# A change to a kernel

A Trainium2 kernel in raw Bass. Each change is traced through the code before it is run; then its result is given, and at the end why.

## The reference

~~~python
import numpy as np
import jax
import jax.numpy as jnp
def _softmax(x, axis=-1):
    return jax.nn.softmax(x, axis=axis)
def _gelu(x):
    return jax.nn.gelu(x, approximate=True)
def _silu(x):
    return jax.nn.silu(x)
def _sigmoid(x):
    return jax.nn.sigmoid(x)
def _layernorm(x, axis=-1, eps=1e-05):
    m = jnp.mean(x, axis=axis, keepdims=True)
    v = jnp.var(x, axis=axis, keepdims=True)
    return (x - m) / jnp.sqrt(v + eps)
def _scatter_add(tgt, idx, src, axis=0):
    return tgt.at[idx].add(src)
def _segment_sum(src, seg, n):
    return jax.ops.segment_sum(src, seg, n)
kernel_name = 'mk_flamingo_gated_d1_seqx_r8_8587a5'
def setup_inputs(seed: int=0):
    np.random.seed(seed)
    _w = jnp.asarray
    def _rec_inputs():
        import jax
        import jax.numpy as jnp
        _rk = jax.random.key(seed)
        x = 0.0002417 + 0.9998 * jax.random.normal(jax.random.fold_in(_rk, 1), (16, 256, 128), jnp.float32)
        _lenS = 256 - jax.random.randint(jax.random.fold_in(_rk, 7), (16,), 0, max(1, 256 // 4) + 1, jnp.int32)
        _lenS2 = 1601 - jax.random.randint(jax.random.fold_in(_rk, 8), (16,), 0, max(1, 1601 // 4) + 1, jnp.int32)
        _ctx_1024P = jax.random.normal(jax.random.fold_in(_rk, 11), (16, 16, 128), jnp.float32)
        _ctx_1024c = jax.random.dirichlet(jax.random.fold_in(_rk, 511), 0.3 * jnp.ones((16,), jnp.float32), (16, 1601))
        _ctx_1024t = jnp.einsum('bsk,bkd->bsd', _ctx_1024c, _ctx_1024P)
        _ctx_1024t = _ctx_1024t * jax.lax.rsqrt(jnp.mean(jnp.square(_ctx_1024t)) + 1e-12) * 0.953939
        ctx_1024 = 7.22013e-05 + 1.00017 * (_ctx_1024t + 0.3 * jax.random.normal(jax.random.fold_in(_rk, 611), (16, 1601, 128), jnp.float32))
        _g = jax.random.normal(jax.random.fold_in(_rk, 9001), (2, 1), jnp.float32)
        _g = jnp.sign(_g) * jnp.maximum(jnp.abs(_g), 1.0) + (_g == 0) * 1.0
        g_xattn = _g[0]
        g_ffn = _g[1]
        return (x, ctx_1024, g_xattn, g_ffn)
    x, ctx_1024, g_xattn, g_ffn = _rec_inputs()
    def _L0_xattn_setup():
        import jax, jax.numpy as jnp
        import numpy as np
        D_MODEL = 128
        B, S = (4, 256)
        key = jax.random.key(seed)
        ks = jax.random.split(key, 10)
        s = 1.0 / np.sqrt(D_MODEL)
        return {'k': jax.random.normal(ks[0], (B, S, D_MODEL), jnp.float32), 'v': jax.random.normal(ks[1], (B, S, D_MODEL), jnp.float32), 'q': jax.random.normal(ks[2], (B, S, D_MODEL), jnp.float32), 'Wk': jax.random.normal(ks[3], (D_MODEL, D_MODEL), jnp.float32) * s, 'Wv': jax.random.normal(ks[4], (D_MODEL, D_MODEL), jnp.float32) * s, 'bv': jnp.zeros((D_MODEL,), jnp.float32), 'Wq': jax.random.normal(ks[5], (D_MODEL, D_MODEL), jnp.float32) * s, 'bq': jnp.zeros((D_MODEL,), jnp.float32), 'Wo': jax.random.normal(ks[6], (D_MODEL, D_MODEL), jnp.float32) * s, 'bo': jnp.zeros((D_MODEL,), jnp.float32)}
    _L0_xattn_all = _L0_xattn_setup()
    _L0_xattn_in = {k: v for k, v in _L0_xattn_all.items() if k in ('Wk', 'Wv', 'bv', 'Wq', 'bq', 'Wo', 'bo')}
    del _L0_xattn_all
    def _L0_ffn_setup():
        import jax, jax.numpy as jnp
        import numpy as np
        S, B, D, FF, E = (128, 2, 128, 256, 8)
        key = jax.random.key(seed)
        ks = jax.random.split(key, 8)
        s = 0.02
        return {'hidden_states': jax.random.normal(ks[0], (S, B, D), dtype=jnp.float32), 'router_w': jax.random.normal(ks[1], (E, D), dtype=jnp.float32) * s, 'expert_gate': jax.random.normal(ks[2], (E, D, FF), dtype=jnp.float32) * s, 'expert_up': jax.random.normal(ks[3], (E, D, FF), dtype=jnp.float32) * s, 'expert_down': jax.random.normal(ks[4], (E, FF, D), dtype=jnp.float32) * s, 'shared_gate': jax.random.normal(ks[5], (D, FF), dtype=jnp.float32) * s, 'shared_up': jax.random.normal(ks[6], (D, FF), dtype=jnp.float32) * s, 'shared_down': jax.random.normal(ks[7], (FF, D), dtype=jnp.float32) * s}
    _L0_ffn_all = _L0_ffn_setup()
    _L0_ffn_in = {k: v for k, v in _L0_ffn_all.items() if k in ('router_w', 'expert_gate', 'expert_up', 'expert_down', 'shared_gate', 'shared_up', 'shared_down')}
    del _L0_ffn_all
    return {'x': x, 'ctx_1024': ctx_1024, 'g_xattn': g_xattn, 'g_ffn': g_ffn, 'L0_xattn_Wk': _L0_xattn_in['Wk'], 'L0_xattn_Wv': _L0_xattn_in['Wv'], 'L0_xattn_bv': _L0_xattn_in['bv'], 'L0_xattn_Wq': _L0_xattn_in['Wq'], 'L0_xattn_bq': _L0_xattn_in['bq'], 'L0_xattn_Wo': _L0_xattn_in['Wo'], 'L0_xattn_bo': _L0_xattn_in['bo'], 'L0_ffn_router_w': _L0_ffn_in['router_w'], 'L0_ffn_expert_gate': _L0_ffn_in['expert_gate'], 'L0_ffn_expert_up': _L0_ffn_in['expert_up'], 'L0_ffn_expert_down': _L0_ffn_in['expert_down'], 'L0_ffn_shared_gate': _L0_ffn_in['shared_gate'], 'L0_ffn_shared_up': _L0_ffn_in['shared_up'], 'L0_ffn_shared_down': _L0_ffn_in['shared_down']}
def reference(x, ctx_1024, g_xattn, g_ffn, L0_xattn_Wk, L0_xattn_Wv, L0_xattn_bv, L0_xattn_Wq, L0_xattn_bq, L0_xattn_Wo, L0_xattn_bo, L0_ffn_router_w, L0_ffn_expert_gate, L0_ffn_expert_up, L0_ffn_expert_down, L0_ffn_shared_gate, L0_ffn_shared_up, L0_ffn_shared_down):
    import jax
    import jax.numpy as jnp
    def _L0_xattn_ref(k, v, q, Wk, Wv, bv, Wq, bq, Wo, bo):
        import jax, jax.numpy as jnp
        import numpy as np
        D_MODEL = 128
        B, S = (4, 256)
        kp = jnp.einsum('bsd,ed->bse', k, Wk)
        vp = jnp.einsum('bsd,ed->bse', v, Wv) + bv
        qp = jnp.einsum('bsd,ed->bse', q, Wq) + bq
        scale = 1.0 / jnp.sqrt(jnp.float32(kp.shape[-1]))
        scores = jnp.einsum('bqd,bkd->bqk', qp, kp) * scale
        probs = jax.nn.softmax(scores, axis=-1)
        ctx = jnp.einsum('bqk,bkd->bqd', probs, vp)
        return jnp.einsum('bqd,ed->bqe', ctx, Wo) + bo
    def _L0_ffn_ref(hidden_states, router_w, expert_gate, expert_up, expert_down, shared_gate, shared_up, shared_down):
        import jax, jax.numpy as jnp
        import numpy as np
        S, B, D, FF, E = (128, 2, 128, 256, 8)
        seq, bs, d = hidden_states.shape
        n_experts = expert_gate.shape[0]
        x = hidden_states.reshape(-1, d)
        logits = jnp.einsum('td,ed->te', x, router_w)
        top_logit = jnp.max(logits, axis=-1)
        top_idx = jnp.argmax(logits, axis=-1)
        score = jax.nn.sigmoid(top_logit)
        onehot = jax.nn.one_hot(top_idx, n_experts, dtype=x.dtype)
        xs = x * score[:, None]
        g = jnp.einsum('td,edf->etf', xs, expert_gate)
        u = jnp.einsum('td,edf->etf', xs, expert_up)
        h = jax.nn.silu(g) * u
        eo = jnp.einsum('etf,efd->etd', h, expert_down)
        moe_out = jnp.einsum('te,etd->td', onehot, eo)
        sh = jax.nn.silu(x @ shared_gate) * (x @ shared_up) @ shared_down
        return (moe_out + sh).reshape(seq, bs, d)
    x = x + jnp.tanh(g_xattn[0]) * _L0_xattn_ref(ctx_1024, ctx_1024, _layernorm(x, axis=-1), L0_xattn_Wk, L0_xattn_Wv, L0_xattn_bv, L0_xattn_Wq, L0_xattn_bq, L0_xattn_Wo, L0_xattn_bo)
    x = x + jnp.tanh(g_ffn[0]) * _L0_ffn_ref(_layernorm(x, axis=-1), L0_ffn_router_w, L0_ffn_expert_gate, L0_ffn_expert_up, L0_ffn_expert_down, L0_ffn_shared_gate, L0_ffn_shared_up, L0_ffn_shared_down)
    return x
_drawn_inputs = setup_inputs
def setup_inputs(seed=0):
    import zlib
    import numpy as np
    out = dict(_drawn_inputs(seed))
    spreads = {'L0_xattn_bv': (0.0, 0.1), 'L0_xattn_bq': (0.0, 0.431), 'L0_xattn_bo': (0.0, 0.1)}
    factors = {'L0_ffn_router_w': 8.0,
     'L0_ffn_expert_gate': 8.0,
     'L0_ffn_expert_up': 8.0,
     'L0_ffn_expert_down': 8.0,
     'L0_ffn_shared_gate': 8.0,
     'L0_ffn_shared_up': 7.941,
     'L0_ffn_shared_down': 7.992}
    for name, (base, spread) in spreads.items():
        noise = np.random.default_rng([zlib.crc32(name.encode()), seed]).standard_normal(out[name].shape)
        drawn = base * np.exp(spread * noise) if base else spread * noise
        out[name] = jnp.asarray(drawn.astype(out[name].dtype))
    for name, factor in factors.items():
        out[name] = (out[name] * factor).astype(out[name].dtype)
    return out
~~~

## The kernel

This version passes the check below. Parts that the changes do not touch are left out, as marked.

~~~python
import concourse.bass as bass
from concourse import mybir
from contextlib import ExitStack
F32 = mybir.dt.float32
F32R = mybir.dt.float32r
BF16 = mybir.dt.bfloat16
I32 = mybir.dt.int32
U32 = mybir.dt.uint32
ALU = mybir.AluOpType
ACT = mybir.ActivationFunctionType
AX = mybir.AxisListType
def flamingo_layer(nc, x, ctx_t, ctx_n, ctx_tail, weights, bias_row, expert_gu, expert_down, shared_gu, shared_down, out):
    B, D, NK = ctx_t.shape
    T = x.shape[1] // 128
    NT = B * T
    E = expert_down.shape[0]
    FF = expert_down.shape[1]
    FC = FF // 128
    BANK = 512
    KC = -(-NK // 128)
    KF = NK // 128
    KR = NK - KF * 128
    SB = -(-NK // BANK)
    NKP = NK + NK % 2
    HALF = KC // 2 * 128
# ... lines 26 to 42 left out
    token_y = nc.dram_tensor("token_y", ((NT + EMPTY) * 128, D), F32).ap()
    ctx = ExitStack()
    with ctx:
        def sb(name, shape, dt=F32):
            return ctx.enter_context(nc.sbuf_tensor(name, shape, dt))
        def pb(name, shape, dt=F32):
            return ctx.enter_context(nc.psum_tensor(name, shape, dt))
        X = sb("X", [128, B, T, D])
        ctx_raw = [sb(f"ctx_raw{i}", [128, NKP]) for i in range(2)]
        ctx_hi = [sb(f"ctx_hi{i}", [128, NKP], F32R) for i in range(2)]
        ctx_lo = [sb(f"ctx_lo{i}", [128, NKP], F32R) for i in range(2)]
# ... lines 54 to 65 left out
        w_in = sb("w_in", [128, 4 * D + E + 2])
        w_q, w_k, w_v, w_o = (w_in[:, n * D:(n + 1) * D] for n in range(4))
        w_router = w_in[:, 4 * D:4 * D + E]
        b_q, b_v = (w_in[:, 4 * D + E + n:4 * D + E + n + 1] for n in range(2))
        row_in = sb("row_in", [128, D + 2])
# ... lines 71 to 73 left out
        b_vo = sb("b_vo", [128, D])
# ... lines 75 to 80 stand in the diff
        powers = sb("powers", [128, 2, T])
# ... lines 82 to 87 left out
        mx = sb("mx", [128, 2, 2])
        neg_max = sb("neg_max", [128, 2])
        den = sb("den", [128, 2, T, 2])
        den_sum = sb("den_sum", [128, T])
# ... lines 92 to 102 left out
        first = sb("first", [128, T])
# ... lines 104 to 110 left out
        xs = [sb(f"xs{i}", [128, T, D + 1]) for i in range(2)]
        number_i = sb("number_i", [128, 2 * T], I32)
# ... lines 113 to 148 left out
        ps_gu = [ps_s[:, 0:BANK], ps_s[:, BANK:2 * BANK]]
# ... lines 150 to 156 stand in the diff
                 "query_done q_hi_ready q_lo_ready ctx_hi_ready ctx_lo_ready pv_done o_ready proj_done "
                 "den_part den_ready x_bias_ready x2_ready stats2_part stats2_ready "
                 "veps2_ready rstd2_ready xn2_ready xn2_turned xn2_new_ready xn2_hi_ready logits_done "
# ... lines 160 to 162 left out
        S = {n: ctx.enter_context(nc.semaphore(n)) for n in names}
        def ring(name, n):
            return [ctx.enter_context(nc.semaphore(f"{name}{i}")) for i in range(n)]
# ... lines 166 to 171 left out
        def wait(eng, name, count):
# ... lines 173 to 178 stand in the diff
            def alone(b):
                step(b, b // 2, b % 2, lambda k: 0 <= b + k < B)
            for b in range(5):
                alone(b)
            with eng.Fori(2, 2 + E // 2) as i:
                step(2 * i + 1, i, 1, lambda k: True)
                step(2 * i + 2, i + 1, 0, lambda k: True)
            for b in range(5 + E, B + behind):
                alone(b)
        SEGMENTS = [(0, EARLY, 0, False), (EARLY, NJ, 0, True), (EARLY + NJ, NT - EARLY, EARLY, False)]
        def starting(b):
            return type(b) is int and b == 0
        def splits(b):
            return type(b) is not int or b == 4
        def over_items(eng, base, count, step):
            def alone(m):
                step(m, m // DEPTH, m % DEPTH, lambda k: 0 <= m + k < count)
            first = 2 if base else 4
# ... lines 197 to 206 left out
        def close_region(eng, e, done):
            n = eng.value_load(count_i[0:1, e:e + 1], min_val=0, max_val=NT * 128)
            eng.dma_start(sorted_x[bass.ds(n + e * REGION * 128, 128), :], empty[:, e, :]).then_inc(S[done], 16)
# ... lines 210 to 230 stand in the diff
                settle(sp)
# ... lines 232 to 285 left out
        def _(pool):
            pool.memset(ident[:, :], 0.0).then_inc(S["const_ready"], 1)
            pool.memset(ones[:, :], 1.0).then_inc(S["const_ready"], 1)
            pool.memset(before[:, :], 1.0).then_inc(S["const_ready"], 1)
            pool.memset(powers[:, 0, :], -0.5).then_inc(S["const_ready"], 1)
            pool.memset(powers[:, 1, :], -1.0).then_inc(S["const_ready"], 1)
            pool.iota(rank_i[:, :, :], pattern=[[0, T], [-1, E]], base=E, channel_multiplier=0).then_inc(S["const_ready"], 1)
            pool.iota(slot_i[:, :, :], pattern=[[1, SLOTS], [0, 1]], base=0, channel_multiplier=0).then_inc(S["const_ready"], 1)
            pool.iota(region_i[:, :, :], pattern=[[0, T], [REGION * 128, E]], base=0, channel_multiplier=0).then_inc(S["matrix_ready"], 1)
            pool.iota(number_i[:, :], pattern=[[1, 2 * T]], base=0, channel_multiplier=NT).then_inc(S["const_ready"], 1)
            pool.iota(empty_i[:, :], pattern=[[128, EMPTY]], base=NT * 128, channel_multiplier=1).then_inc(S["const_ready"], 1)
            pool.wait_ge(S["const_ready"], 9)
            pool.affine_select(out=ident[:, :], in_=ident[:, :], compare_op=ALU.not_equal, fill=1.0, base=0,
                               pattern=[[-1, 128]], channel_multiplier=1).then_inc(S["matrix_ready"], 1)
            pool.affine_select(out=before[:, :], in_=before[:, :], compare_op=ALU.is_gt, fill=0.0, base=0,
                               pattern=[[1, 128]], channel_multiplier=-1).then_inc(S["matrix_ready"], 1)
# ... lines 302 to 307 left out
                pool.tensor_copy(empty[:, :, D:D + 1].rearrange("p n o -> p (n o)"), empty_i[:, :]).then_inc(S["numbered"], 1)
            def reciprocal_std(b, par):
                wait(pool, "stats_ready", b + 1)
                settle(pool)
                pool.tensor_scalar(mv[:, par, :, 1], mv[:, par, :, 1], EPS, None, ALU.add).then_inc(S["veps_ready"], 1)
                wait(pool, "veps_ready", b + 1)
                pool.tensor_tensor(rstd[:, par, :], mv[:, par, :, 1], powers[:, 0, :], ALU.pow).then_inc(S["rstd_ready"], 1)
            def reciprocal_std2(b, par):
                wait(pool, "stats2_ready", b + 1)
                settle(pool)
                pool.tensor_scalar(mv2[:, par, :, 1], mv2[:, par, :, 1], EPS, None, ALU.add).then_inc(S["veps2_ready"], 1)
                wait(pool, "veps2_ready", b + 1)
# ... lines 320 to 327 stand in the diff
                settle(pool)
                pool.tensor_tensor(w_gu_lo[:, cols], w_raw[par][:, :], w_gu_hi[:, cols].bitcast(F32),
                                   ALU.subtract).then_inc(S["w_lo_ready"], 1)
            def add_bias(b):
                wait(pool, "xn_ready", b + 1)
                settle(pool)
# ... lines 334 to 340 stand in the diff
                wait(pool, "score_part", b + 1)
                pool.tensor_tensor(score[:, :], e_top[:, par, :], powers[:, 1, :], ALU.pow).then_inc(S["score_ready"], 1)
                wait(pool, "score_ready", b + 1)
                wait(pool, scattered[par], 16 * T * half)
                if type(b) is not int or b >= 2:
                    wait(pool, "numbered", b + 2)
                    settle(pool)
                    pool.tensor_scalar(xs[par][:, :, D:D + 1], xs[par][:, :, D:D + 1], float(2 * T), None,
                                       ALU.add).then_inc(S["numbered"], 1)
# ... lines 350 to 355 stand in the diff
                settle(pool)
                for t in range(T):
# ... lines 358 to 371 stand in the diff
            number_rows()
            reciprocal_std(1, 1)
# ... lines 374 to 381 stand in the diff
            def scatter_result(j, group, k):
# ... lines 383 to 399 left out
        def _(act):
# ... lines 401 to 404 left out
            def keep_xn_t(b):
                wait(act, "xt_done", b + 1)
                wait(act, "query_done", b)
                act.activation(xn_t[:, :], ps_q[:, 0:T * 128], ACT.Copy).then_inc(S["xt_ready"], 1)
            def query_high(b, par):
                wait(act, "query_done", b + 1)
                wait(act, "scores_done", 2 * SB * (b - 1))
                act.activation(q_hi[par][:, :], ps_q[:, T * 128:], ACT.Identity, bias=c_qk[:, 0:1]).then_inc(S["q_hi_ready"], 1)
            def exponentials(b, par, t, parts):
                tile = T * b + t
                if 0 in parts:
                    wait(act, "neg_max_ready", tile + 1)
                    wait(act, "turned_done", 4 * (tile - 1))
                for k in parts:
                    lo, hi = ((0, HALF), (HALF, NK))[k]
                    act.activation(probs[t][:, lo:hi], ps_s[:, 2 * BANK * k:2 * BANK * k + hi - lo], ACT.Exp, bias=neg_max[:, t:t + 1],
                                   accum_out=den[:, par, t, k:k + 1]).then_inc(S["exp_done"], 1)
            def keep_turned(b, par, t, g):
                if t == 0:
                    wait(act, "pv_done", b - 1)
                wait(act, "turned_done", 4 * (T * b + t) + g + 1)
                act.activation(probs_t[par][:, 4 * g:4 * g + 4, t, :],
                               ps_t[0][:, :].rearrange("p (c q) -> p c q", c=4), ACT.Copy).then_inc(S["pt_act"], 1)
# ... lines 428 to 431 left out
            def keep_xn2(b):
                wait(act, "xn2_turned", b + 1)
                wait(act, "logits_done", b)
                act.activation(xn2_new[:, :], ps_q[:, 0:T * 128], ACT.Copy).then_inc(S["xn2_new_ready"], 1)
                act.activation(xn2_hi[:, bass.ds(T * b, T), :], ps_q[:, 0:T * 128].rearrange("p (t q) -> p t q", t=T),
                               ACT.Copy).then_inc(S["xn2_hi_ready"], 1)
            def exp_top(b, par):
                wait(act, "top_ready", b + 1)
                wait(act, "score_ready", b - 1)
                act.activation(e_top[:, par, :], top[:, par, :], ACT.Exp, scale=-1.0).then_inc(S["e_top_ready"], 1)
            def split_high(n, par, e):
                cols = bass.ds(e * 2 * FF, 2 * FF)
                wait(act, "w_gu_in", 16 * n + 16)
                settle(act)
                act.activation(w_gu_hi[:, cols], w_raw[par][:, :], ACT.Copy).then_inc(S["w_hi_ready"], 1)
# ... lines 447 to 493 stand in the diff
            for base, count, tile0, experts in SEGMENTS:
                def stage_high(m, j):
                    if type(m) is not int or m > 1:
                        wait(act, "gu_done", base + m - 1)
# ... lines 498 to 518 left out
        def _(dve):
# ... lines 520 to 523 left out
            def statistics(b, par):
# ... lines 525 to 535 left out
            def normalize(b, par):
                wait(dve, "rstd_ready", b + 1)
                wait(dve, "xt_done", b)
                for t in range(T):
                    last = dve.tensor_scalar(xn[:, t, :], X[:, b, t, :], mv[:, par, t, 0:1], rstd[:, par, t:t + 1],
                                             ALU.subtract, ALU.mult)
                last.then_inc(S["xn_ready"], 1)
            def keep_xn2_lo(b):
                wait(dve, "xn2_hi_ready", b + 1)
                settle(dve)
                dve.tensor_tensor(xn2_lo[:, bass.ds(T * b, T), :], xn2_new[:, :].rearrange("p (t q) -> p t q", t=T),
                                  xn2_hi[:, bass.ds(T * b, T), :].bitcast(F32), ALU.subtract).then_inc(S["xn2_lo_ready"], 1)
            def part_max(b, t, k):
                tile = T * b + t
                lo, hi = ((0, HALF), (HALF, NK))[k]
                wait(dve, "scores_done", SB * tile + 2 * k + 2)
# ... lines 552 to 558 stand in the diff
                wait(dve, "turned_done", 4 * (T * b + t) + g + 1)
                if g == 1:
                    dve.tensor_copy(probs_t[par][:, 4:8, t, :], ps_t[1][:, :].rearrange("p (c q) -> p c q", c=4)).then_inc(S["pt_dve"], 1)
                else:
                    dve.tensor_copy(probs_t[par][0:KR, KF, t, :], ps_t[1][0:KR, 0:128]).then_inc(S["pt_dve"], 1)
            def query_low(b, par):
                wait(dve, "q_hi_ready", b + 1)
                dve.scalar_tensor_tensor(out=q_lo[par][:, :], in0=ps_q[:, T * 128:], scalar=c_qk[:, 0:1],
                                         in1=q_hi[par][:, :].bitcast(F32), op0=ALU.add, op1=ALU.subtract).then_inc(S["q_lo_ready"], 1)
# ... lines 568 to 574 stand in the diff
                wait(dve, "proj_done", b + 1)
# ... lines 576 to 580 left out
            def statistics2(b, par):
# ... lines 582 to 593 left out
            def normalize2(b, par):
                wait(dve, "rstd2_ready", b + 1)
                wait(dve, "xn2_turned", b - 1)
                wait(dve, "xs_ready", b - 1)
                for t in range(T):
                    last = dve.tensor_scalar(xn2[par][:, t, :], X[:, b, t, :], mv2[:, par, t, 0:1], rstd2[:, par, t:t + 1],
                                             ALU.subtract, ALU.mult)
                last.then_inc(S["xn2_ready"], 1)
            def bcast(v):
                return v.rearrange("p (t o) -> p t o", o=1).to_broadcast([128, T, E])
            def find_top(b, par):
                wait(dve, "logits_done", b + 1)
                wait(dve, "e_top_ready", b - 1)
                dve.tensor_reduce(top[:, par, :], ps_logit, AX.X, ALU.max).then_inc(S["top_ready"], 1)
                wait(dve, "top_ready", b + 1)
                wait(dve, "route_step", 3 * b)
                dve.tensor_tensor(tie[:, :, :], ps_logit, bcast(top[:, par, :]), ALU.is_equal).then_inc(S["route_step"], 1)
            def choose(b, par):
                wait(dve, "route_step", 3 * b + 1)
                dve.tensor_tensor(tie[:, :, :], tie[:, :, :], rank_f[:, :, :], ALU.mult).then_inc(S["route_step"], 1)
                wait(dve, "route_step", 3 * b + 2)
                dve.tensor_reduce(first[:, :], tie[:, :, :], AX.X, ALU.max).then_inc(S["route_step"], 1)
                wait(dve, "route_step", 3 * b + 3)
                dve.tensor_tensor(onehot[:, par, :, :], tie[:, :, :], bcast(first[:, :]), ALU.is_equal).then_inc(S["onehot_ready"], 1)
                wait(dve, "onehot_ready", b + 1)
                wait(dve, "seen_step", b)
# ... lines 620 to 626 stand in the diff
                dve.tensor_tensor(place[:, :, :], place[:, :, :], onehot[:, par, :, :], ALU.mult).then_inc(S["place_step"], 1)
                wait(dve, "place_step", 3 * b + 2)
                dve.tensor_reduce(row_f[:, :], place[:, :, :], AX.X, ALU.add).then_inc(S["place_step"], 1)
                wait(dve, "place_step", 3 * b + 3)
                wait(dve, scattered[par], 16 * T * half)
                dve.tensor_copy(row_new[par][:, :], row_f[:, :]).then_inc(S["row_ready"], 1)
                dve.tensor_tensor(seen[:, 0, :], seen[:, 1, :], onehot[:, par, 1, :], ALU.add).then_inc(S["seen_step"], 1)
# ... lines 634 to 697 stand in the diff
            dve.tensor_copy(slot_f[:, :, :], slot_i[:, :, :]).then_inc(S["rank_ready"], 1)
            dve.wait_ge(S["rank_ready"], 3)
            dve.tensor_tensor(up_to[:, :, :], rank_f[:, 0, :].rearrange("p (o f) -> p o f", o=1).to_broadcast([128, E, E]),
# ... lines 701 to 731 left out
            def find_tiles():
                table(lambda: dve.scalar_tensor_tensor(out=slot_tile[:, :], in0=slot_expert[:, :], scalar=float(REGION),
                                                       in1=slot_base[:, :], op0=ALU.mult, op1=ALU.subtract))
                table(lambda: dve.tensor_tensor(slot_tile[:, :], slot_tile[:, :], slot_f[:, :, :].rearrange("p j o -> p (j o)"), ALU.add))
                table(lambda: dve.tensor_scalar(slot_expert[:, :], slot_expert[:, :], float(E - 1), None, ALU.min))
                dve.wait_ge(S["table_step"], steps[0])
# ... lines 738 to 751 stand in the diff
                    keep_xn2_lo(B - 1)
                elif m == 9:
# ... lines 754 to 811 left out
        def _(pe):
            pe.wait_ge(S["const_ready"], 9)
            for n in range(WARM):
                pe.matmul(ps_s[:, 0:128], ones[:, :], ones[:, :], start=True, stop=True)
# ... lines 816 to 822 stand in the diff
            def query(b):
                wait(pe, "xt_ready", b + 1)
# ... lines 825 to 833 stand in the diff
                cols = slice(first, min(first + BANK, (HALF, NKP)[k // 2]))
# ... lines 835 to 839 left out
            def turn_probs(b, t, g):
# ... lines 841 to 849 left out
            def weigh(b, half, par, chunks):
# ... lines 851 to 870 left out
            def places(b, par):
                wait(pe, "seen_ready", b + 1)
                pe.matmul(flat(ps_place), ones[:, :], flat(seen[:, :, :]), start=True, stop=False)
# ... lines 874 to 886 stand in the diff
            def step(b, half, par, has):
                earlier = half + (par - 1) // 2
                for k in range(SB):
                    if has(0):
# ... lines 891 to 942 stand in the diff
                    pe.matmul(ps_count, ones[:, :], seen[:, 1, :], start=True, stop=False)
                    pe.matmul(ps_count, ones[:, :], onehot[:, 1, 1, :], start=False, stop=True).then_inc(S["counted"], 1)
            pe.wait_ge(S["ld_ffn"], 16)
# ... lines 946 to 953 left out
            for base, count, tile0, experts in SEGMENTS:
                snapped = {}
                def weights(k):
# ... lines 957 to 1012 left out
def kernel(**inputs):
# ... lines 1014 to 1018 left out
    B, NK, D = ctx.shape
# ... lines 1020 to 1039 left out
~~~

## The check

Each version is built for the chip and then run in the instruction-level simulator with its race detector on. The run must end, and the outputs must be finite and agree with the reference within bounds. A version can fail by a data race, a semaphore race, a deadlock, NaN or inf, wrong values, a read of memory that it has not written, or a refusal by the build. The simulator fills memory that was never written with NaN and refuses most reads of bytes that still belong to an earlier tile.

## Change 1, to the kernel above

~~~diff
--- before.py
+++ after.py
@@ -75,6 +75,7 @@
         b_v_cols = o_t[:, 0:128]
         g_tanh = sb("g_tanh", [128, 2])
         ident = sb("ident", [128, 128])
+        act_first = sb("act_first", [128, 1])
         ones = sb("ones", [128, 128], BF16)
         empty = sb("empty", [128, EMPTY, D + 1])
         before = sb("before", [128, 128], BF16)
@@ -150,7 +151,7 @@
         ps_ht = [ps_s[:, 2 * BANK:3 * BANK], ps_s[:, 3 * BANK:4 * BANK]]
         ps_y = ps_t
         ps_x = [ps_q, ps_o]
-        names = ("ld_x ld_x_rest ld_w ld_ffn pads_stored more_pads_stored zeros_stored "
+        names = ("ld_x ld_x_mid ld_x_rest ld_w ld_row ld_ffn pads_stored more_pads_stored zeros_stored "
                  "settled const_ready matrix_ready pad_ready gates_ready bias_cols fold_done fold_ready "
                  "scores_done max_part neg_max_ready exp_done turned_done pt_act pt_dve "
                  "stats_part stats_ready veps_ready rstd_ready xn_ready xt_done xt_ready "
@@ -173,6 +174,9 @@
             if type(count) is int and count <= 0:
                 return
             eng.wait_ge(S[name] if type(name) is str else name, count)
+        def piece(k):
+            first = k // 2 * HALF + k % 2 * BANK
+            return first, min(first + BANK, (HALF, NK)[k // 2])
         def settle(eng):
             eng.sem_inc(S["settled"], 1)
         def over_batches(eng, step, behind):
@@ -210,21 +214,22 @@
         @block.sync
         def _(sp):
             sp.dma_start(X[:, 0:2, :, :], x[0:2].rearrange("b (p t) d -> p b t d", t=T)).then_inc(S["ld_x"], 16)
+            sp.dma_start(w_in[:, :], weights).then_inc(S["ld_w"], 16)
             sp.dma_start(ctx_raw[0][:, 0:NK], ctx_t[0]).then_inc(ctx_t_in[0], 16)
-            sp.dma_start(w_in[:, :], weights).then_inc(S["ld_w"], 16)
-            sp.dma_start(row_in[:, :], bias_row.rearrange("(o d) -> o d", o=1).to_broadcast([128, D + 2])).then_inc(S["ld_w"], 16)
+            sp.dma_start(row_in[:, :], bias_row.rearrange("(o d) -> o d", o=1).to_broadcast([128, D + 2])).then_inc(S["ld_row"], 16)
             def load_rows(b, par):
                 sp.dma_start(ctx_rows[par][:, 0:KF, :], ctx_n[b]).then_inc(ctx_n_in[par], 16)
                 sp.dma_start(ctx_rows[par][0:KR, KF, :], ctx_tail[b]).then_inc(ctx_n_in[par], 16)
             sp.dma_start(ctx_raw[1][:, 0:NK], ctx_t[1]).then_inc(ctx_t_in[1], 16)
+            sp.dma_start(X[:, 2:4, :, :], x[2:4].rearrange("b (p t) d -> p b t d", t=T)).then_inc(S["ld_x_mid"], 16)
             load_rows(0, 0)
-            sp.dma_start(X[:, 2:B, :, :], x[2:B].rearrange("b (p t) d -> p b t d", t=T)).then_inc(S["ld_x_rest"], 16)
+            sp.dma_start(X[:, 4:B, :, :], x[4:B].rearrange("b (p t) d -> p b t d", t=T)).then_inc(S["ld_x_rest"], 16)
             load_rows(1, 1)
             sp.wait_ge(S["numbered"], 4)
             sp.dma_start(sorted_x[E * REGION * 128:, :].rearrange("(n p) d -> p n d", p=128),
                          empty[:, E:, :]).then_inc(S["zeros_stored"], 16)
             def load_context(b, par):
-                wait(sp, "ctx_lo_ready", b - 1)
+                wait(sp, "ctx_lo_ready", SB * (b - 1))
                 settle(sp)
                 sp.dma_start(ctx_raw[par][:, 0:NK], ctx_t[b]).then_inc(ctx_t_in[par], 16)
                 wait(sp, "pv_done", b - 1)
@@ -320,8 +325,11 @@
                 pool.tensor_tensor(rstd2[:, par, :], mv2[:, par, :, 1], powers[:, 0, :], ALU.pow).then_inc(S["rstd2_ready"], 1)
             def low_part(b, par):
                 wait(pool, "ctx_hi_ready", b + 1)
-                pool.tensor_tensor(ctx_lo[par][:, 0:NK], ctx_raw[par][:, 0:NK], ctx_hi[par][:, 0:NK].bitcast(F32),
-                                   ALU.subtract).then_inc(S["ctx_lo_ready"], 1)
+                wait(pool, "ctx_lo_ready", SB * b)
+                for k in range(SB):
+                    lo, hi = piece(k)
+                    pool.tensor_tensor(ctx_lo[par][:, lo:hi], ctx_raw[par][:, lo:hi], ctx_hi[par][:, lo:hi].bitcast(F32),
+                                       ALU.subtract).then_inc(S["ctx_lo_ready"], 1)
             def split_low(n, par, e):
                 cols = bass.ds(e * 2 * FF, 2 * FF)
                 wait(pool, "w_hi_ready", n + 1)
@@ -334,7 +342,7 @@
                 pool.tensor_tensor(X[:, b, :, :], X[:, b, :, :],
                                    b_vo[:, :].rearrange("p (o d) -> p o d", o=1).to_broadcast([128, T, D]),
                                    ALU.add).then_inc(S["x_bias_ready"], 1)
-            def scatter(b, half, par):
+            def scale_rows(b, half, par):
                 wait(pool, "e_top_ready", b + 1)
                 settle(pool)
                 pool.tensor_scalar(e_top[:, par, :], e_top[:, par, :], 1.0, None, ALU.add).then_inc(S["score_part"], 1)
@@ -350,6 +358,7 @@
                 pool.tensor_tensor(xs[par][:, :, 0:D], xn2[par][:, :, :],
                                    score[:, :].rearrange("p (t o) -> p t o", o=1).to_broadcast([128, T, D]),
                                    ALU.mult).then_inc(S["xs_ready"], 1)
+            def scatter(b, par):
                 wait(pool, "row_ready", b + 1)
                 wait(pool, "xs_ready", b + 1)
                 wait(pool, "numbered", b + 3)
@@ -358,14 +367,18 @@
                     pool.indirect_dma_start(sorted_x[:, :], bass.IndirectOffsetOnAxis(row_new[par][:, t:t + 1], 0),
                                             xs[par][:, t, :], None).then_inc(scattered[par], 16)
             def step(b, half, par, has):
+                if has(-4):
+                    scale_rows(b - 4, half - 2, par)
                 if has(-2):
                     reciprocal_std2(b - 2, par)
+                if has(-4):
+                    scatter(b - 4, par)
                 if has(1) and not starting(b):
-                    reciprocal_std(b + 1, 1 - par)
                     low_part(b + 1, 1 - par)
+                if has(2):
+                    reciprocal_std(b + 2, par)
+                if has(1):
                     add_bias(b + 1)
-                if has(-3):
-                    scatter(b - 3, half + (par - 3) // 2, 1 - par)
                 if splits(b):
                     split_low(b - 4, par, b - 5 if type(b) is not int else E)
             reciprocal_std(0, 0)
@@ -374,8 +387,7 @@
             low_part(1, 1)
             pool.wait_ge(S["fold_ready"], 4)
             add_bias(0)
-            add_bias(1)
-            over_batches(pool, step, 3)
+            over_batches(pool, step, 4)
             pool.wait_ge(S["table_ready"], 1)
             for e in range(E // 2, E):
                 close_region(pool, e, "more_pads_stored")
@@ -447,47 +459,45 @@
             def step(b, half, par, has):
                 if has(-1):
                     keep_turned(b - 1, 1 - par, 1, 0)
+                if has(0):
+                    exponentials(b, par, 0, (0,))
+                if has(1):
+                    keep_xn_t(b + 1)
+                if has(0):
+                    exponentials(b, par, 0, (1,))
+                if has(-1):
                     keep_turned(b - 1, 1 - par, 1, 2)
-                if starting(b):
-                    keep_xn_t(1)
-                if has(0):
-                    exponentials(b, par, 0, (0, 1))
-                if starting(b):
-                    query_high(1, 1)
-                if has(-3):
-                    exp_top(b - 3, 1 - par)
-                if has(-2):
-                    keep_xn2(b - 2)
-                if has(0):
-                    keep_turned(b, par, 0, 0)
+                if has(1):
+                    query_high(b + 1, 1 - par)
                 if has(1) and not starting(b):
                     high_part(b + 1, half + (par + 1) // 2, 1 - par)
                 if has(0):
+                    keep_turned(b, par, 0, 0)
+                    exponentials(b, par, 1, (0, 1))
                     keep_turned(b, par, 0, 2)
-                if has(1) and not starting(b):
-                    keep_xn_t(b + 1)
-                if has(0):
-                    exponentials(b, par, 1, (0,))
-                if has(1) and not starting(b):
-                    query_high(b + 1, 1 - par)
-                if has(0):
-                    exponentials(b, par, 1, (1,))
+                if has(-2):
+                    keep_xn2(b - 2)
+                if splits(b):
+                    split_high(b - 4, par, b - 5 if type(b) is not int else E)
+                if has(-3):
+                    exp_top(b - 3, 1 - par)
                 if has(-1):
                     keep_o(b - 1)
-                if splits(b):
-                    split_high(b - 4, par, b - 5 if type(b) is not int else E)
+            act.wait_ge(S["const_ready"], 9)
+            act.activation(act_first[:, :], powers[:, 0, 0:1], ACT.Exp)
+            keep_xn_t(0)
             act.wait_ge(S["pad_ready"], 5)
             high_part(0, 0, 0)
-            act.wait_ge(S["ld_w"], 16 * 2)
-            act.activation(g_tanh[:, :], row_in[:, D:D + 2], ACT.Tanh).then_inc(S["gates_ready"], 1)
-            keep_xn_t(0)
             act.wait_ge(S["fold_ready"], 2)
             query_high(0, 0)
+            act.wait_ge(S["ld_row"], 16)
+            act.activation(g_tanh[:, :], row_in[:, D:D + 2], ACT.Tanh).then_inc(S["gates_ready"], 1)
             high_part(1, 0, 1)
             over_batches(act, step, 1)
-            exp_top(B - 2, 0)
             def finish(m):
-                if m == 4:
+                if m == 1:
+                    exp_top(B - 2, 0)
+                elif m == 4:
                     keep_xn2(B - 1)
                 elif m == 7:
                     exp_top(B - 1, 1)
@@ -552,7 +562,7 @@
                 dve.tensor_reduce(mx[:, t, k:k + 1], ps_s[:, 2 * BANK * k:2 * BANK * k + hi - lo], AX.X, ALU.max, negate=True).then_inc(S["max_part"], 1)
                 if k == 1:
                     wait(dve, "max_part", 2 * tile + 2)
-                    dve.tensor_tensor(neg_max[:, t:t + 1], mx[:, t, 0:1], mx[:, t, 1:2], ALU.min).then_inc(S["neg_max_ready"], 1)
+                    dve.tensor_reduce(neg_max[:, t:t + 1], mx[:, t, :], AX.X, ALU.min).then_inc(S["neg_max_ready"], 1)
             def keep_turned(b, par, t, g):
                 if t == 0:
                     wait(dve, "pv_done", b - 1)
@@ -568,7 +578,7 @@
             def result(b, par):
                 wait(dve, "exp_done", 2 * T * b + 2 * T)
                 wait(dve, "x2_ready", b)
-                dve.tensor_tensor(den_sum[:, :], den[:, par, :, 0], den[:, par, :, 1], ALU.add).then_inc(S["den_part"], 1)
+                dve.tensor_reduce(den_sum[:, :], den[:, par, :, :], AX.X, ALU.add).then_inc(S["den_part"], 1)
                 wait(dve, "den_part", b + 1)
                 dve.reciprocal(den_inv[:, :], den_sum[:, :]).then_inc(S["den_ready"], 1)
                 wait(dve, "den_ready", b + 1)
@@ -620,7 +630,6 @@
                 dve.tensor_tensor(seen[:, 1, :], seen[:, 0, :], onehot[:, par, 0, :], ALU.add).then_inc(S["seen_ready"], 1)
             def add_region(b):
                 wait(dve, "places_done", b + 1)
-                wait(dve, "xn2_hi_ready", b + 2 if type(b) is not int or b < B - 2 else b + 1)
                 dve.tensor_tensor(place[:, :, :], ps_place, region_f[:, :, :], ALU.add).then_inc(S["place_step"], 1)
             def find_place(b, half, par):
                 wait(dve, "place_step", 3 * b + 1)
@@ -634,64 +643,67 @@
                 wait(dve, "row_ready", b + 1)
                 settle(dve)
             def step(b, half, par, has):
+                if has(-3):
+                    find_top(b - 3, 1 - par)
+                if has(-4):
+                    add_region(b - 4)
                 if has(-2):
                     result(b - 2, par)
-                    statistics2(b - 2, par)
                 if has(0):
                     part_max(b, 0, 0)
+                    part_max(b, 0, 1)
                 if has(-1):
                     keep_turned(b - 1, 1 - par, 1, 1)
-                if has(0):
-                    part_max(b, 0, 1)
+                if has(-2):
+                    statistics2(b - 2, par)
+                if has(-1):
+                    keep_turned(b - 1, 1 - par, 1, 3)
+                if has(-4):
+                    find_place(b - 4, half - 2, par)
+                if has(1):
+                    query_low(b + 1, 1 - par)
                 if has(-2):
                     normalize2(b - 2, par)
-                if type(b) is int and b == 1:
-                    dve.wait_ge(S["ld_x_rest"], 16)
-                if starting(b):
-                    query_low(1, 1)
-                elif has(1):
-                    statistics(b + 1, 1 - par)
-                if has(-1):
-                    keep_turned(b - 1, 1 - par, 1, 3)
-                if has(1) and not starting(b):
-                    normalize(b + 1, 1 - par)
-                if has(-3):
-                    add_region(b - 3)
                 if has(0):
                     part_max(b, 1, 0)
+                    part_max(b, 1, 1)
                     keep_turned(b, par, 0, 1)
-                if has(-2):
-                    find_top(b - 2, par)
+                if has(2):
+                    if type(b) is int and b == 0:
+                        dve.wait_ge(S["ld_x_mid"], 16)
+                    elif type(b) is int and b == 2:
+                        dve.wait_ge(S["ld_x_rest"], 16)
+                    statistics(b + 2, par)
                 if has(0):
-                    part_max(b, 1, 1)
                     keep_turned(b, par, 0, 3)
+                if has(-3):
+                    choose(b - 3, 1 - par)
+                if has(2):
+                    normalize(b + 2, par)
                 if has(-2):
                     keep_xn2_lo(b - 2)
-                if has(-3):
-                    find_place(b - 3, half + (par - 3) // 2, 1 - par)
-                if has(-2):
-                    choose(b - 2, par)
-                if has(1) and not starting(b):
-                    query_low(b + 1, 1 - par)
             dve.wait_ge(S["ld_x"], 16)
             statistics(0, 0)
+            dve.wait_ge(S["ld_w"], 16)
+            dve.tensor_copy(b_v_cols[:, :], b_v.to_broadcast([128, 128])).then_inc(S["bias_cols"], 1)
             normalize(0, 0)
-            dve.wait_ge(S["ld_w"], 16 * 2)
-            dve.tensor_copy(b_v_cols[:, :], b_v.to_broadcast([128, 128])).then_inc(S["bias_cols"], 1)
             dve.wait_ge(S["fold_done"], 1)
             dve.tensor_scalar(m_qk[:, :], ps_o[:, 0:128], SCALE, None, ALU.mult).then_inc(S["fold_ready"], 1)
             dve.tensor_scalar(c_qk[:, :], ps_o[:, 384:385], SCALE, None, ALU.mult).then_inc(S["fold_ready"], 1)
+            statistics(1, 1)
             dve.wait_ge(S["ctx_hi_ready"], 1)
-            dve.tensor_tensor(ctx_lo[0][:, 0:NK], ctx_raw[0][:, 0:NK], ctx_hi[0][:, 0:NK].bitcast(F32),
-                              ALU.subtract).then_inc(S["ctx_lo_ready"], 1)
-            query_low(0, 0)
-            statistics(1, 1)
+            for k in range(SB):
+                lo, hi = piece(k)
+                dve.tensor_tensor(ctx_lo[0][:, lo:hi], ctx_raw[0][:, lo:hi], ctx_hi[0][:, lo:hi].bitcast(F32),
+                                  ALU.subtract).then_inc(S["ctx_lo_ready"], 1)
+                if k == 0:
+                    query_low(0, 0)
+            normalize(1, 1)
             dve.wait_ge(S["gates_ready"], 1)
             dve.tensor_scalar(w_vo[:, :], ps_o[:, 128:256], g_tanh[:, 0:1], None, ALU.mult).then_inc(S["fold_ready"], 1)
             dve.tensor_tensor(b_vo[:, :], ps_o[:, 256:384], row_in[:, 0:D], ALU.add).then_inc(S["bias_cols"], 1)
             dve.wait_ge(S["bias_cols"], 2)
             dve.tensor_scalar(b_vo[:, :], b_vo[:, :], g_tanh[:, 0:1], None, ALU.mult).then_inc(S["fold_ready"], 1)
-            normalize(1, 1)
             dve.wait_ge(S["matrix_ready"], 3)
             dve.tensor_copy(rank_f[:, :, :], rank_i[:, :, :]).then_inc(S["rank_ready"], 1)
             dve.tensor_copy(region_f[:, :, :], region_i[:, :, :]).then_inc(S["rank_ready"], 1)
@@ -738,14 +750,20 @@
                 dve.tensor_copy(slot_tile_i[:, :], slot_tile[:, :]).then_inc(S["table_ready"], 1)
                 dve.tensor_copy(slot_weight_i[:, :], slot_expert[:, :]).then_inc(S["table_ready"], 1)
             def finish(m):
-                if m == 1:
+                if m == 0:
+                    find_top(B - 2, 0)
+                    add_region(B - 3)
+                elif m == 1:
                     result(B - 1, 1)
                     statistics2(B - 1, 1)
                 elif m == 2:
+                    find_place(B - 3, B // 2 - 2, 1)
+                    choose(B - 2, 0)
+                elif m == 3:
+                    normalize2(B - 1, 1)
+                elif m == 4:
                     add_region(B - 2)
                     find_place(B - 2, B // 2 - 1, 0)
-                elif m == 3:
-                    normalize2(B - 1, 1)
                 elif m == 6:
                     find_top(B - 1, 1)
                     choose(B - 1, 1)
@@ -816,7 +834,8 @@
             def turn_x(b):
                 wait(pe, "xn_ready", b + 1)
                 wait(pe, "q_lo_ready", b)
-                wait(pe, "route_step", 3 * (b - 3) + 1)
+                wait(pe, "route_step", 3 * (b - 4) + 1 if type(b) is not int or b >= 4 else 0)
+                wait(pe, "place_step", 3 * (b - 5) + 1 if type(b) is not int or b >= 5 else 0)
                 for t in range(T):
                     last = pe.transpose(ps_q[:, t * 128:(t + 1) * 128], xn[:, t, :], ident[:, :])
                 last.then_inc(S["xt_done"], 1)
@@ -825,9 +844,10 @@
                 pe.matmul(ps_q[:, T * 128:], m_qk[:, :], xn_t[:, :], start=True, stop=True).then_inc(S["query_done"], 1)
             def scores(b, par, t, k):
                 tile = T * b + t
-                if t == 0 and k == 0:
-                    wait(pe, "ctx_lo_ready", b + 1)
-                    wait(pe, "q_lo_ready", b + 1)
+                if t == 0:
+                    wait(pe, "ctx_lo_ready", SB * b + k + 1)
+                    if k == 0:
+                        wait(pe, "q_lo_ready", b + 1)
                 if k % 2 == 0:
                     wait(pe, "exp_done", 2 * (tile - 1) + k // 2 + 1)
                 first = k // 2 * HALF + k % 2 * BANK
@@ -874,13 +894,16 @@
                 pe.matmul(flat(ps_place), before[:, :], flat(onehot[:, par, :, :]), start=False, stop=True).then_inc(S["places_done"], 1)
             def turn_xn2(b, par):
                 wait(pe, "xn2_ready", b + 1)
+                wait(pe, "route_step", 3 * (b - 1) + 1 if type(b) is not int or b >= 1 else 0)
+                wait(pe, "place_step", 3 * (b - (2 if type(b) is not int or b < B - 1 else 1)) + 1 if type(b) is not int or b >= 2 else 0)
+                if type(b) is not int or b + 3 < B:
+                    wait(pe, "q_lo_ready", b + 4)
                 for t in range(T):
                     last = pe.transpose(ps_q[:, t * 128:(t + 1) * 128], xn2[par][:, t, :], ident[:, :])
                 last.then_inc(S["xn2_turned"], 1)
             def logits(b):
                 wait(pe, "xn2_new_ready", b + 1)
                 wait(pe, "xn2_hi_ready", b + 1)
-                wait(pe, "place_step", 3 * (b - 1) + 1)
                 for t in range(T):
                     last = pe.matmul(ps_logit[:, t, :], xn2_new[:, t * 128:(t + 1) * 128], w_router, start=True, stop=True)
                 last.then_inc(S["logits_done"], 1)
@@ -891,52 +914,57 @@
                         scores(b, par, 0, k)
                     if k == 0 and has(-2):
                         project(b - 2)
-                    if k < 3 and has(-1):
-                        turn_probs(b - 1, 1, k)
-                if starting(b):
-                    turn_x(1)
-                    query(1)
                 if has(-1):
+                    turn_probs(b - 1, 1, 0)
+                    turn_probs(b - 1, 1, 1)
+                if has(1):
+                    turn_x(b + 1)
+                if has(-1):
+                    turn_probs(b - 1, 1, 2)
                     weigh(b - 1, earlier, 1 - par, range(0, 4))
                     turn_probs(b - 1, 1, 3)
-                    weigh(b - 1, earlier, 1 - par, range(4, 6))
+                if has(1):
+                    query(b + 1)
+                if has(0):
+                    for k in range(SB):
+                        scores(b, par, 1, k)
+                    turn_probs(b, 0, 0)
+                    turn_probs(b, 0, 1)
+                if has(-2):
+                    turn_xn2(b - 2, par)
+                if has(0):
+                    turn_probs(b, 0, 2)
+                if has(-1):
+                    weigh(b - 1, earlier, 1 - par, range(4, 8))
+                if has(0):
+                    turn_probs(b, 0, 3)
+                if has(-1):
+                    weigh(b - 1, earlier, 1 - par, range(8, KC))
+                if has(-2):
+                    wait(pe, "xn2_hi_ready", b - 1)
                 if has(-3):
                     places(b - 3, 1 - par)
                 if has(-2):
-                    turn_xn2(b - 2, par)
-                for k in range(SB):
-                    if has(0):
-                        scores(b, par, 1, k)
-                        turn_probs(b, 0, k)
-                    if k == 1 and has(-2):
-                        logits(b - 2)
-                if has(1) and not starting(b):
-                    turn_x(b + 1)
-                if has(-1):
-                    weigh(b - 1, earlier, 1 - par, range(6, 9))
-                if has(1) and not starting(b):
-                    query(b + 1)
-                if has(-1):
-                    weigh(b - 1, earlier, 1 - par, range(9, KC))
-            pe.wait_ge(S["matrix_ready"], 3)
-            turn_x(0)
-            pe.wait_ge(S["ld_w"], 16 * 2)
+                    logits(b - 2)
+            pe.wait_ge(S["ld_w"], 16)
             pe.wait_ge(S["bias_cols"], 1)
             pe.matmul(ps_o[:, 0:128], w_q, w_k, start=True, stop=True)
             pe.matmul(ps_o[:, 384:385], w_k, b_q, start=True, stop=True)
             pe.matmul(ps_o[:, 128:256], w_v, w_o, start=True, stop=True)
             pe.matmul(ps_o[:, 256:384], b_v_cols[:, :], w_o, start=True, stop=True).then_inc(S["fold_done"], 1)
+            pe.wait_ge(S["matrix_ready"], 3)
+            turn_x(0)
             pe.wait_ge(S["fold_ready"], 2)
             query(0)
             over_batches(pe, step, 1)
             def finish(m):
                 if m == 0:
                     project(B - 1)
-                elif m == 1:
+                elif m == 3:
                     places(B - 2, 0)
-                elif m == 4:
+                elif m == 5:
                     turn_xn2(B - 1, 1)
-                elif m == 5:
+                elif m == 6:
                     logits(B - 1)
                 elif m == 8:
                     places(B - 1, 1)
~~~

### Trace

1. The hunks in order.
 - New SBUF `act_first`, 4 bytes per partition. New semaphores `ld_x_mid`, `ld_row`. New helper `piece(k)`.
 - SP: `ld_w` now counts one DMA, `row_in` counts on `ld_row`, and X arrives as 0:2, 2:4 and 4:B. `load_context` waits `SB * (b - 1)`.
 - Pool: `low_part` runs in SB pieces, `scatter` is split into `scale_rows` and `scatter` four batches late, and `reciprocal_std` runs two ahead.
 - ACT: step reordered, an early Exp, and `exp_top` at tail m 1.
 - DVE: two reductions replace `tensor_tensor`. `add_region` loses its `xn2_hi_ready` wait. The step, preamble and tail are reordered.
 - PE: new waits in `turn_x`, `scores` and `turn_xn2`. `logits` loses its place wait. The step, preamble and tail are reordered.

2. Pieces. B=16, NK=1601, KC=13, SB=4, HALF=768. `piece` gives 0:512, 512:768, 768:1280 and 1280:1601, the same starts as `scores`. Does k=3 read column 1601 unwritten? `scores` slices to NKP=1602. ACT passes `pad_ready` 5 before `high_part(0, 0, 0)`, and the ctx_lo pieces follow `ctx_hi_ready`. The pad writes themselves are left out, and neither the pad column nor that order changes.

3. `ctx_lo_ready`. DVE raises it 1..4 for batch 0. Pool `low_part(1,1)` waits `SB * b` = 4 before its first increment, so no Pool increment can satisfy PE's batch-0 waits 1..4. Batch 1 waits 5..8, and batch 7 waits 29..32. `load_context(2)` waits 4, so ctx_raw[0] has been consumed. Closed.

4. Loads. The only increment of `ld_w` is now one DMA of 16, and the printed waits became 16. DVE reads `row_in[:, 0:D]` without its own `ld_row` wait. It passes `gates_ready`, which ACT raises after `ld_row` 16. `statistics(2)` comes at b=0 behind `ld_x_mid`, and `statistics(4)` at b=2 behind `ld_x_rest`. `add_bias(b+1)` waits `xn_ready` b+2, so it also follows the load.

5. The early Exp reads `powers[:, 0, 0:1]`. `const_ready` has five memsets and the rank, slot, number and empty iotas, which make 9, and ACT waits 9. Nothing printed reads `act_first`.

6. New reductions. `mx[:, t, :]` holds two negated maxima, so min gives the negated overall maximum. `den[:, par, :, :]` is [128,2,2] reduced along X to [128,2]. Could exponentials of batch b overwrite den while `result(b-2)` reads it? `exponentials(b,...)` waits `neg_max_ready`, which DVE raises after `result(b-2)` in its FIFO. Closed.

7. The ps_q bank. The definitions of `ps_logit` and `ps_place` are left out, but the waits of `turn_x` suggest they share the bank of ps_q, so that is assumed. The Trainium skill's PSUM page says any two engines in one bank and quadrant collide, reads against reads included, so every pair needs an order.
 Take step b=7.
 - PE `turn_x(8)` waits `q_lo_ready` 8, `route_step` 13 (`find_top(4)` done) and `place_step` 10 (`add_region(3)` done).
 - ACT `keep_xn_t(8)` follows `xt_done`, and `query(8)` follows `xt_ready`. `query_high(8)` and `query_low(8)` follow in a chain.
 - `turn_xn2(5)` waits `q_lo_ready` 9, meaning `query_low(8)`, together with `route_step` 13 and `place_step` 10.
 - ACT `keep_xn2(5)` follows `xn2_turned` 6. PE then waits `xn2_hi_ready` 6, which covers both activations, before `places(4)` and `logits(5)`.

8. Does the dropped wait in `add_region` open a collision? `add_region(4)` runs in step 8 after `find_top(5)`, which waits `logits_done` 6. The write of `logits(5)` is therefore over, and ACT's last ps_q read preceded `places(4)`. ACT's next read needs `turn_x(9)`, which waits `place_step` 13. Closed. The place wait dropped from `logits(5)` was for `add_region(4)`, which now runs after it; `add_region(3)` is covered by `turn_xn2(5)`'s wait, earlier on PE.

9. First and last trips of that bank. `turn_xn2(0)` at step 2 waits `q_lo_ready` 4, which `query_low(3)` of the same step raises; PE issued `query(3)` earlier. `turn_xn2(1)` skips the place wait, as `places(0)` first runs later in step 3. `turn_xn2(2)` waits `place_step` 1, which is `add_region(0)` in DVE step 4. For 13 and 14 the q_lo wait is absent, but `turn_xn2(12)` already waited 16. `turn_xn2(15)` waits `place_step` 43, which is `add_region(14)`.

10. Cycle in a steady step?
 - PE: scores(b,0), `project(b-2)`, turn_probs 0 and 1, `turn_x(b+1)`, turn_probs 2, part of weigh, turn_probs 3, query, scores(b,1).
 - DVE reaches `keep_turned(b-1,...,1)` after part_max, which needs only scores(b,0). `query_low(b+1)` needs ACT `query_high(b+1)`, whose `query_done` PE issues before scores(b,1).
 - ACT's second exponential of tile (b,0) stands behind `keep_xn_t(b+1)`, and `turn_x` was issued before scores(b,1).
 - DVE `normalize2(b-2)` needs Pool `scale_rows(b-4)`, first in Pool's step, and `exp_top(b-4)` from ACT step b-1. Pool's `scatter(b-4)` needs `find_place(b-4)`, which DVE runs before `normalize2`.
 - ACT `keep_xn2(b-2)` stands behind `keep_turned(b,...,2)`, whose transposes PE issues before its hi wait. No cycle.

11. Reused buffers. xn: `normalize(b+2)` waits `xt_done` b+2. xn2_new: `keep_xn2(b-2)` waits a turn that needs `normalize2(b-2)`, behind `keep_xn2_lo(b-3)` on DVE. xn2: `normalize2(b-2)` waits `xs_ready` b-3, meaning `scale_rows(b-4)`. seen and onehot: `find_place(b-4)` precedes `choose(b-3)` on DVE. xs: batch 6 waits scattered[0] 96, its three earlier even batches.

12. Preamble. PE's fold waits `bias_cols` 1, raised by DVE after `ld_w`. `turn_x(0)` needs `normalize(0,0)`, before DVE's `fold_done` wait. ACT `keep_xn_t(0)` depends on nothing later on ACT. `query_low(0, 0)` sits after piece 0, and `query_high(0,0)` needs `fold_ready` 2, raised earlier on DVE. `normalize(1,1)` waits `xt_done` 1. No cycle.

13. Tail. Loop steps end at b=16 on PE and ACT, and Pool ends at 19, so `scale_rows(15)` runs. The DVE loop call is left out; the old tail's first add_region, B-2, fits the same end of 16. DVE m0 runs `find_top(14)` and `add_region(13)`, and m2 runs `find_place(13, 6, 1)` with 13//2=6. PE `places(14)` at m3 waits `seen_ready` from `choose(14)` at DVE m2, so both reads are over.
 One place has less slack: ACT `keep_xn2(15)` stays at m 4 while `turn_xn2(15)` moved from PE m 4 to m 5. ACT blocks until PE passes the stages before that call. Whether those need ACT work from after its m 4 call depends on the item stages, which are left out. This stays open as a possible deadlock; no printed line makes it one.

14. weigh now takes chunks 0:4, 4:8 and 8:13, matching the groups of four that `keep_turned` writes, with all 13 covered. Its body is left out. No other printed matmul enters ps_o between its parts.

15. Weighing. No printed line yields a race, stale read or wrong count. The riskiest new access is `add_region` without its ACT wait; `find_top` ahead of it on DVE and the `place_step` waits in `turn_x` and `turn_xn2` close it. The remaining risk is the tail skew between ACT m 4 and PE m 5. The forecast is a pass.

Verdict before the run: it passes the check (chance of passing: 77 in 100).

### Result

The version produced NaN or inf.

~~~text
NonfiniteError: token_y has 256 nan elements, 0.048828125%
~~~

## Trying a fix

The message counts 256 NaN elements in token_y, which is two rows of 128. The change calls `scale_rows(b - 4, ...)`, so the loop's first trip, b = 5, handles batch 1 with a symbolic b. `type(b) is not int` then holds and the guard `b >= 2` is bypassed: 2*T = 4 is added to batch 1's numbers, and every odd batch stays 4 too high. Batch 15's partition p likely takes rows 32*(p+1)+2 and +3, leaving rows 2 and 3 unwritten. The old lag of three gave the loop batch 2 first. A repair must skip batches 0 and 1 without a symbolic test. Advancing the numbers three batches late, apart from scaling, does so and keeps every `numbered` count. No other printed `type(b)` guard slips this way.

~~~diff
--- before.py
+++ after.py
@@ -351,12 +351,15 @@
                 wait(pool, "score_ready", b + 1)
                 wait(pool, scattered[par], 16 * T * half)
+                settle(pool)
+                pool.tensor_tensor(xs[par][:, :, 0:D], xn2[par][:, :, :],
+                                   score[:, :].rearrange("p (t o) -> p t o", o=1).to_broadcast([128, T, D]),
+                                   ALU.mult).then_inc(S["xs_ready"], 1)
+            def advance_numbers(b, half, par):
                 if type(b) is not int or b >= 2:
+                    wait(pool, scattered[par], 16 * T * half)
                     wait(pool, "numbered", b + 2)
                     settle(pool)
                     pool.tensor_scalar(xs[par][:, :, D:D + 1], xs[par][:, :, D:D + 1], float(2 * T), None,
                                        ALU.add).then_inc(S["numbered"], 1)
-                pool.tensor_tensor(xs[par][:, :, 0:D], xn2[par][:, :, :],
-                                   score[:, :].rearrange("p (t o) -> p t o", o=1).to_broadcast([128, T, D]),
-                                   ALU.mult).then_inc(S["xs_ready"], 1)
             def scatter(b, par):
                 wait(pool, "row_ready", b + 1)
@@ -380,4 +383,6 @@
                 if has(1):
                     add_bias(b + 1)
+                if has(-3):
+                    advance_numbers(b - 3, half + (par - 3) // 2, 1 - par)
                 if splits(b):
                     split_low(b - 4, par, b - 5 if type(b) is not int else E)
~~~

Integer steps 3 and 4 skip batches 0 and 1, the loop advances batches 2 to 9, and the tail reaches batch 15 at b = 18. Each advance waits for the scatter of two batches earlier, issued one step before, so the number column is free and no cycle forms. `numbered` still reaches b + 3 before `scatter(b)`, and the next increment follows that count. A second fault hidden by the NaN rows, or in left-out item stages, remains the main risk. Chance of passing: 88 in 100.

The patched version passed the check.

The pass bears out the cause and shows no second fault behind it; no chip ran it. It is a cure: odd batches get their own numbers back. Which rows stayed unwritten is worked out from `number_i` and the message, since the bodies of `number_rows` and `scatter_result` are mostly left out. "A repair must skip batches 0 and 1" is too strong. The patch does skip them, since both reach the kept guard as ints, but lowering `xs[1]`'s starting numbers by 4 and recounting the `numbered` waits would give the same numbers (not run). Given up: Pool waits for `scattered` one step earlier. The unconditional `settle(pool)` was not tested alone.

## Why change 1 failed

A test on `type(b)` sees only how `over_batches` passes the step: ints 0 to 4, loop values for 5 to 12, then ints again from 13. It is right only while the lag hands batches 0 and 1 to int steps. The old call `scatter(b - 3, ...)` met them at steps 3 and 4, and that alone protected them. By this arithmetic a chip would also be harmed: odd batches' expert results likely go to wrong tokens (not run).

The trace in hindsight. Step 11 is where the place was missed. It checked xs only for reuse, through `scattered`, and never opened the guard or the number column `xs[par][:, :, D:D + 1]`. Step 1 noted the later lag, but no step asked which batch first arrives as a loop value. The printed `for b in range(5)` and `with eng.Fori(2, 2 + E // 2) as i:` answer that, and running batch 1 by hand through the guard would have shown the extra addition.

The `numbered` counts were not recounted either. The extra increment leaves `wait(pool, "numbered", b + 3)` one short for batches from 1 on, if `number_rows` contributes the four that SP's `numbered` wait suggests.

Step 13 left a tail deadlock open between ACT and PE. The patched version keeps `keep_xn2(B - 1)` at m 4 beside PE's `turn_xn2(B - 1, 1)` at m 5, and it passes, so that skew does not deadlock in the check. Step 15's forecast rested on the `ps_q` ordering and did not test this data path. Its sentence that no printed line yields a wrong count was false: the guard in `scale_rows` is printed. So the tail skew was not the only remaining risk, as that step also said.

To carry over. When a change shifts the pipeline lag of a call in a partly unrolled loop, or how much of the loop is unrolled, list which items arrive as Python ints and which as loop values, and run every `type(b) is not int` guard for the items that its int condition singles out, first or last, checking both the values it updates and the semaphore counts it adds.
